# A change to a kernel

A Trainium2 kernel in raw Bass. Each change is traced through the code before it is run; then its result is given, and at the end why.

## The inputs

The reference program's inputs, by name, type and shape:

~~~text
x: float32 [8, 512, 256]
ctx_1024: float32 [8, 64, 256]
mask_BxSxS2_ff1: float32 [8, 512, 64]
L0_xattn_WQ: float32 [256, 256]
L0_xattn_bQ: float32 [256]
L0_xattn_WK: float32 [256, 256]
L0_xattn_bK: float32 [256]
L0_xattn_WV: float32 [256, 256]
L0_xattn_bV: float32 [256]
L0_xattn_Wp: float32 [256, 256]
L0_xattn_bp: float32 [256]
L0_ffn_W1: float32 [256, 1024]
L0_ffn_b1: float32 [1024]
L0_ffn_W2: float32 [1024, 256]
L0_ffn_b2: float32 [256]
L0_ffn_ln_gamma: float32 [256]
L0_ffn_ln_beta: float32 [256]
L0_ffn_Wr: float32 [256, 8]
L0_ffn_br: float32 [8]
~~~

## The kernel

This version passes the check below. Parts that the changes do not touch are left out, as marked.

~~~python
from contextlib import ExitStack
import concourse.bass as bass
from concourse import mybir
ALU = mybir.AluOpType
ACT = mybir.ActivationFunctionType
AX = mybir.AxisListType
F32 = mybir.dt.float32
F32R = mybir.dt.float32r
BF16 = mybir.dt.bfloat16
U16 = mybir.dt.uint16
U32 = mybir.dt.uint32
P = 128
# ... lines 13 to 19 left out
        self.handle, self.per = handle, per
    def at(self, batch, count=None):
        return batch * self.per + (self.per if count is None else count)
def build_program(nc, x, ctx_in, mask, WQ, bQ, WK, bK, WV, bV, Wp, bp,
                  W1, b1, W2, b2, gamma, beta, Wr, br, out):
    B, S, D = x.shape
    CT = ctx_in.shape[1]
    F = W1.shape[1]
    E = Wr.shape[1]
    H = 16
    DK = D // H
    NT = S // P
    DC = D // P
    FC = F // P
    HH = H // 2
    R = S // H
# ... lines 36 to 42 stand in the diff
        k = max(1, int(n * SPARSITY / 2))
        return n - k + 1 if top else k
    RANKS = [rank(D * F, s % 2 == 0) for s in range(4)]
    NS = len(RANKS)
    BIAS_N = [(slice(0, FC), F), (slice(FC, FC + DC), D)]
    WN = D * F // P
    ctx = ExitStack()
    def sb(name, shape, dt=F32):
        return ctx.enter_context(nc.sbuf_tensor(name, shape, dt))
    def sig(name, per=1):
        return Signal(ctx.enter_context(nc.semaphore(name)), per)
# ... lines 54 to 63 stand in the diff
        n = 1
        for d in shape:
            n *= d
        ap = region[:, start:start + n]
# ... lines 68 to 71 left out
    region_a = sb("region_a", [P, 6 * H * CT])
    region_b = sb("region_b", [P, 2 * WN])
    region_c = [sb(f"region_c_{n}", [P, 4 * S], F32R) for n in ("hi", "lo")]
    region_d = [sb(f"region_d_{n}", [P, DC * S], F32R) for n in ("hi", "lo")]
# ... lines 76 to 79 left out
    sc = view(region_a, 0, 2, H * CT)
    pr = view(region_a, 2 * H * CT, 2, H * CT)
    pT = view(region_a, 4 * H * CT, 2, G * P)
    wraw = view(region_b, 0, 2, WN)
    x2T = view(region_b, 0, DC, S)
    yT = view(region_b, DC * S, DC, S)
    g = view(region_b, 2 * DC * S, 4, S)
    wagain = view(region_a, 0, 2, WN)
    tier = view(region_a, 2 * WN, WN)
    cT = [view(r, 0, DC, B * CT) for r in region_c]
    kT = [view(r, DC * B * CT, DC, B * CT) for r in region_c]
    gs = [view(r, 0, 4, S) for r in region_c]
    wkv = [view(r, 0, 2, DC, D) for r in region_d]
    oT = [view(r, 0, DC, S) for r in region_d]
    ident = sb("ident", [P, P])
    ones = sb("ones", [P, P])
    ones_bf = sb("ones_bf", [P, 2], BF16)
    mhalf = sb("mhalf", [P, NT])
    epsb = sb("epsb", [P, NT])
    wqp = [sb(f"wqp_{n}", [P, 2, DC, D], F32R) for n in ("hi", "lo")]
    bq = sb("bq", [P, DC])
    rows = sb("rows", [P, 3, D])
    bkb, bvb, bpb = (rows[:, n, :] for n in range(3))
    w1s = [sb(f"w1_{n}", [P, DC * F], F32R) for n in ("hi", "lo")]
    w2s = [sb(f"w2_{n}", [P, FC * D], F32R) for n in ("hi", "lo")]
    bias = sb("bias", [P, 2, FC + DC])
# ... lines 106 to 119 left out
    seen = [sb(f"seen{n}", [P, F + D], BF16) for n in range(2)]
# ... lines 121 to 129 left out
    xa = sb("xa", [P, NT, D])
    x2 = sb("x2", [P, NT, D])
    keep = sb("keep", [P, NT, D])
    mk = sb("mk", [P, NT, CT])
# ... lines 134 to 136 left out
    rstd = [sb(f"rstd{n}", [P, NT]) for n in range(2)]
    nmean = [sb(f"nmean{n}", [P, NT]) for n in range(2)]
    shiftby = [sb(f"shiftby{n}", [P, NT]) for n in range(2)]
    rvar = sb("rvar", [P, NT])
    rrstd = sb("rrstd", [P, NT])
    carry = sb("carry", [P, 1])
    tick = sb("tick", [P, 1])
# ... lines 144 to 155 stand in the diff
    lmx = sb("lmx", [P, NT])
    s8 = sb("s8", [P, NT])
    s7 = sb("s7", [P, NT])
    p0 = sb("p0", [P, NT])
# ... lines 160 to 163 left out
    ld_row = [sem(f"ld_row_{n}") for n in ("bk", "bv", "bp")]
# ... lines 165 to 168 left out
    eye_ready = sem("eye_ready")
    proj_hi = [sem(f"proj_hi_{n}") for n in "qkvp"]
# ... lines 171 to 175 left out
    kv_biased = sem("kv_biased")
    kv_out = sem("kv_out")
    kk_in = sem("kk_in")
    k_turned = sem("k_turned")
# ... lines 180 to 185 stand in the diff
    route_sum = sem("route_sum")
    route_ready = sem("route_ready")
    key_ready = sem("key_ready")
    state_ready = sem("state_ready")
# ... lines 190 to 209 left out
    xr_in = sig("xr_in", 16 * CC)
# ... lines 211 to 213 left out
    k_in = sig("k_in", 16 * HH)
    q_out = sig("q_out", 2 * 16 * DC)
    q_in = sig("q_in", 2 * 16)
    ln = [dict(stats=sig(f"ln{n}_stats", NT), mean=sig(f"ln{n}_mean", NT), var=sig(f"ln{n}_var", 2),
               rstd=sig(f"ln{n}_rstd"), shift=sig(f"ln{n}_shift"), xhat=sig(f"ln{n}_xhat", NT)) for n in range(2)]
    xT_turned = sig("xT_turned")
# ... lines 220 to 222 left out
    q_hi = sig("q_hi", DC)
    q_lo = sig("q_lo", DC)
    s_product = sig("s_product", NT * DC)
    s_masked = sig("s_masked", NT * DC)
# ... lines 227 to 242 stand in the diff
    x2T_out = sig("x2T_out", 16)
    r_product = sig("r_product")
    r_var = sig("r_var", 3)
    r_rstd = sig("r_rstd")
    r_step = sig("r_step", 4)
# ... lines 248 to 250 left out
    ex = [dict(
        x2_hi=sig(f"e{e}_x2_hi"), x2_lo=sig(f"e{e}_x2_lo"),
        h_product=sig(f"e{e}_h_product", FC), gelu=sig(f"e{e}_gelu", FC),
# ... lines 254 to 262 left out
    def totals(k):
        return ps_m[:, 1, 2 * NS + k * NS:2 * NS + (k + 1) * NS]
    def half(k):
        return float(2 ** (BITS[0] - 1 - k) if k < BITS[0] else 2 ** (sum(BITS) - 1 - k))
    def after(b):
        return min(b + 1, B - 1)
    def three(eng, out_ap, a, b, first=True, last=True):
        eng.matmul(out_ap, a[0], b[0], start=first, stop=False)
        eng.matmul(out_ap, a[0], b[1], start=False, stop=False)
        return eng.matmul(out_ap, a[1], b[0], start=False, stop=last)
    turned_in = [ps_l] * (NT - 1) + [ps_y]
    def wait(eng, signal, batch, count=None):
        value = signal.at(batch, count)
        if value > 0:
            eng.wait_ge(signal.handle, value)
# ... lines 278 to 292 left out
    def _(sp):
        def load_x(b):
            wait(sp, ln[0]["xhat"], b - 1)
            sp.dma_start(xa[:], by_token(x[b])).then_inc(x_in.handle, 16)
        def load_residual(b):
            wait(sp, ln[1]["xhat"], b - 1)
            wait(sp, keep_in, b - 1)
            for cc in range(CC):
                sp.dma_start(x2[cc * R:(cc + 1) * R], by_query(x[b], cc)).then_inc(xr_in.handle, 16)
        def store_queries(b):
# ... lines 303 to 321 stand in the diff
            wait(sp, o_product, b - 1)
            for o in range(2):
                sp.dma_start(vbd[CT * o:CT * o + CT, :, DK * o:DK * o + DK],
                             v_scr[b].rearrange("t (c d) -> (t c) d", d=DK).rearrange("(g o k) d -> o k g d", k=CT, o=2)[o]).then_inc(v_in.handle, 16)
        def load_w(n, w):
            sp.dma_start(view(region_a, n * DC * D, DC, D), w.rearrange("(c p) n -> p c n", p=P)).then_inc(ld_w4[n], 16)
        def load_row(n, v):
            sp.dma_start(rows[:, n, :], v.rearrange("(a d) -> a d", a=1).to_broadcast([P, D])).then_inc(ld_row[n], 16)
        with nc.allow_non_contiguous_dma(reason="small vectors laid out by partition"):
# ... lines 331 to 337 left out
            for m in range(DC):
                sp.dma_start(bq[:, m:m + 1], bQ.rearrange("(c d a) -> d c a", d=DK, a=1)[m * (DK // DC):(m + 1) * (DK // DC)]).then_inc(ld_bq, 16)
            sp.dma_start(wraw[:, 0].rearrange("p (c f) -> p c f", c=DC), W1.rearrange("(c p) f -> p c f", p=P)).then_inc(ld_w, 16)
            sp.dma_start(bias[:, 0, 0:FC], b1.rearrange("(c p) -> p c", p=P)).then_inc(ld_w, 16)
            sp.dma_start(bias[:, 0, FC:FC + DC], b2.rearrange("(c p) -> p c", p=P)).then_inc(ld_w, 16)
# ... lines 343 to 345 left out
            sp.dma_start(brow[:, 0:F], b1.rearrange("(a d) -> a d", a=1).to_broadcast([P, F])).then_inc(ld_brow, 16)
            sp.dma_start(brow[:, F:F + D], b2.rearrange("(a d) -> a d", a=1).to_broadcast([P, D])).then_inc(ld_brow, 16)
# ... lines 348 to 350 left out
            sp.dma_start(brb[:], br.rearrange("(a e) -> a e", a=1).to_broadcast([P, E])).then_inc(ld_route, 16)
# ... lines 352 to 355 left out
        for b in range(B):
            sp.dma_start(kk[CT * (b % 2):CT * (b % 2) + CT, b // 2].rearrange("k (h d) -> k h d", d=DK),
                         k_scr[b].rearrange("t (c d) -> (t c) d", d=DK).rearrange("(h k) d -> k h d", k=CT)).then_inc(kk_in, 16)
        sp.wait_ge(kv_biased, 2 * KC)
        sp.dma_start(v_scr.rearrange("b t d -> (b t) d").rearrange("(k p) d -> p k d", p=P), kv[:, 1]).then_inc(kv_out, 16)
        store_queries(0)
# ... lines 362 to 373 stand in the diff
            sp.dma_start(acc_scr[b], acc[:].rearrange("p t d -> p (t d)")).then_inc(ex[0]["acc_io"].handle, 16)
        def body(i, rnd, first=False, last=False):
            if i + 2 < B:
# ... lines 377 to 382 left out
            else:
                wait(sp, o_product, i)
# ... lines 385 to 390 left out
            sp.dma_start(keep[:], x2[:]).then_inc(keep_in.handle, 16)
# ... lines 392 to 408 left out
        def store(b):
            wait(sp, s["mixed"], b)
            for cc in range(CC):
                sp.dma_start(by_query(out[b], cc), acc[cc * R:(cc + 1) * R, :, 0:D]).then_inc(s["out_io"].handle, 16)
# ... lines 413 to 422 left out
    def _(pe):
        def w_of(n, c, cols):
            return [w[:, n, c, cols] for w in wqp]
        def turn_queries_input(b):
            wait(pe, ln[0]["xhat"], b)
            wait(pe, ex[0]["mixed"], b - 3)
            for c in range(DC):
                for t in range(NT):
                    mm = pe.transpose(ps_y[:, c, t * P:(t + 1) * P], xh[0][:, t, c * P:(c + 1) * P], ident[:])
            mm.then_inc(xT_turned.handle, 1)
        def queries(b):
            wait(pe, xT_hi, b)
            wait(pe, xT_lo, b)
            for m in range(DC):
                for c in range(DC):
                    mm = three(pe, ps_y[:, m, :], w_of(0, c, slice(m * P, (m + 1) * P)),
                               [t[:, c, :] for t in xhT], c == 0, c == DC - 1)
                mm.then_inc(q_product.handle, 1)
        def scores(b, j):
            if j == 0:
# ... lines 443 to 455 stand in the diff
                wait(pe, pT_ready, b, j)
            else:
                wait(pe, q_lo, after(b))
                wait(pe, ex[0]["mixed"], b - 2)
            dst = turned_in[j]
            for n in range(G):
                mm = pe.transpose(dst[:, n // 4, (n % 4) * P:(n % 4 + 1) * P], pr[:, j % 2, n * P:(n + 1) * P], ident[:])
            mm.then_inc(p_turned.handle, 1)
        def values(b, j):
# ... lines 465 to 491 stand in the diff
            wait(pe, ln[1]["xhat"], b)
            wait(pe, x2_ready, b)
            for c in range(DC):
                for t in range(NT):
                    mm = pe.transpose(ps_s[:, c, t * P:(t + 1) * P], xh[1][:, t, c * P:(c + 1) * P], ident[:])
# ... lines 497 to 502 stand in the diff
                                   start=c == 0, stop=c == DC - 1)
            mm.then_inc(r_product.handle, 1)
        def hidden(e, b, f):
# ... lines 506 to 515 left out
            for c in range(DC):
                mm = three(pe, ps_l[:, f % 2, :], [w[:, c * F + f * P:c * F + (f + 1) * P] for w in w1s],
                           [t[:, c, :] for t in x2s], c == 0, c == DC - 1)
            mm.then_inc(s["h_product"].handle, 1)
        def output(e, b, f):
# ... lines 521 to 527 left out
            for m in range(DC):
                mm = three(pe, ps_y[:, m, :], [w[:, f * D + m * P:f * D + (m + 1) * P] for w in w2s],
                           [t[:, f % 4, :] for t in gs], f == 0, f == FC - 1)
            mm.then_inc(s["y_step"].handle, 1)
        def turn_y(e, b, dst):
# ... lines 533 to 535 left out
            for t in range(NT):
                for c in range(DC):
                    mm = pe.transpose(dst[:, t // 2, (t % 2) * D + c * P:(t % 2) * D + (c + 1) * P],
                                      yT[:, c, t * P:(t + 1) * P], ident[:])
            mm.then_inc(s["y_turned"].handle, 1)
        def count(k, pair):
            for s in (2 * pair, 2 * pair + 1):
                wait(pe, ind_ready, k, s + 1)
                for c in range(WN // P):
                    mm = pe.matmul(ps_m[:, 1, s:s + 1], ind[s % 2][:, c * P:(c + 1) * P], ones_bf[:, 0:1],
                                   start=c == 0, stop=c == WN // P - 1)
                mm.then_inc(ind_counted.handle, 1)
# ... lines 548 to 550 left out
        def keys_values(n, dst):
            pe.wait_ge(proj_lo[n + 1], 1)
            for k in range(KC):
                for c in range(DC):
                    mm = three(pe, dst[:, k // 2, (k % 2) * D:(k % 2) * D + D],
                               [t[:, c, k * P:(k + 1) * P] for t in cT], [w[:, n, c, :] for w in wkv],
                               c == 0, c == DC - 1)
                mm.then_inc(kv_product, 1)
# ... lines 559 to 563 left out
        pe.wait_ge(eye_ready, 1)
        for c in range(DC):
            for k in range(KC):
                mm = pe.transpose(ps_m[:, c, k * P:(k + 1) * P], ctxt[:, k, c * P:(c + 1) * P], ident[:])
        mm.then_inc(ctx_turned, 1)
        pe.wait_ge(ctx_lo, 1)
        keys_values(0, ps_s)
# ... lines 571 to 575 left out
        for c in range(DC):
            for k in range(KC):
                mm = pe.transpose(ps_s[:, c, k * P:(k + 1) * P], kk[:, k, c * P:(c + 1) * P], ident[:])
        mm.then_inc(k_turned, 1)
# ... lines 580 to 583 left out
        for c in range(DC):
            mm = pe.matmul(ps_m[:, 0, 0:E], ones[:], bw[:, c, :], start=c == 0, stop=c == DC - 1)
        mm.then_inc(route_sum, 1)
        pe.wait_ge(proj_lo[3], 1)
        pe.wait_ge(k_lo, 1)
        scores(0, 0)
        scores(0, 1)
        scores(0, 2)
        pe.wait_ge(route_ready, 1)
# ... lines 593 to 604 stand in the diff
            values(i, 1)
            count(k, 1)
            turn_probs(i, 2)
            turn_probs(i, 3)
            total(k)
            values(i, 2)
# ... lines 611 to 615 left out
            def o(f):
                if not first:
                    output(0, i - 1, f)
# ... lines 619 to 625 stand in the diff
            project(i)
            count(k + 1, 1)
            h(3)
# ... lines 629 to 644 left out
            if not last:
                scores(i + 1, 0)
# ... lines 647 to 650 left out
            if not last:
                scores(i + 1, 1)
            o(6)
            o(7)
            if not last:
                scores(i + 1, 2)
# ... lines 657 to 669 left out
        def last_expert():
            expert_alone(0, B - 1)
            turn_y(0, B - 1, ps_s)
# ... lines 673 to 676 left out
        for b in range(1, B):
            expert_alone(1, b, lambda: turn_y(1, b - 1, ps_m))
        turn_y(1, B - 1, ps_m)
    @block.scalar
    def _(act):
        def high_queries_input(b):
            wait(act, xT_turned, b)
            wait(act, q_product, b - 1)
            act.activation(xhT[0][:], ps_y[:], ACT.Copy).then_inc(xT_hi.handle, 1)
        def high_queries(b):
            wait(act, q_out, b - 1)
            for m in range(DC):
                wait(act, q_product, b, m + 1)
                act.activation(qn[0][:, m, :], ps_y[:, m, :], ACT.Identity, bias=bq[:, m:m + 1]).then_inc(q_hi.handle, 1)
        def probs(b, j):
            wait(act, s_shifted, b, j + 1)
            wait(act, p_turned, b if j >= 2 else b - 1, j - 1 if j >= 2 else j + 3)
            act.activation(pr[:, j % 2, :], sc[:, j % 2, :], ACT.Exp).then_inc(p_exp.handle, 1)
        def turned(b, j):
# ... lines 696 to 703 stand in the diff
            wait(act, x2_turned, b)
            wait(act, x2T_out, b - 1)
            wait(act, r_product, b - 1)
            wait(act, ex[0]["x2_lo"], b - 1)
            act.activation(x2T, ps_s[:], ACT.Copy).then_inc(x2T_ready.handle, 1)
        def router_exp(b):
            wait(act, r_step, b)
            act.activation(lt[:], lg[:], ACT.Exp).then_inc(r_exp.handle, 1)
        def gelu(e, b, f):
            s = ex[e]
            wait(act, s["h_product"], b, f + 1)
            wait(act, s["g_lo"], b if f >= 4 else b - 1, f - 3 if f >= 4 else f + 5)
            act.activation(g[:, f % 4, :], ps_l[:, f % 2, :], ACT.Gelu_apprx_tanh,
                           bias=bias[:, e, f:f + 1]).then_inc(s["gelu"].handle, 1)
            wait(act, s["y_step"], b if f >= 4 else b - 1, f - 3 if f >= 4 else f + 5)
            act.activation(gs[0][:, f % 4, :], ps_l[:, f % 2, :], ACT.Gelu_apprx_tanh,
                           bias=bias[:, e, f:f + 1]).then_inc(s["g_hi"].handle, 1)
        def bias_y(e, b):
# ... lines 722 to 724 left out
            for m in range(DC):
                act.activation(yT[:, m, :], ps_y[:, m, :], ACT.Identity,
                               bias=bias[:, e, FC + m:FC + m + 1]).then_inc(s["y_biased"].handle, 1)
# ... lines 728 to 731 left out
        def order_bias(c):
            if c == 0:
                act.wait_ge(brow_abs, 2)
            part = slice(0, F) if c < FC else slice(F, F + D)
            row = brow[:, part]
            if c:
                act.wait_ge(bias_order, 2 * min(c, DC) + max(c - DC, 0) if c < FC else 2 * (c - FC))
            act.activation(seen[1][:, part], row, ACT.Sign, bias=sabs[:, c:c + 1], scale=-1.0,
# ... lines 740 to 745 stand in the diff
        act.wait_ge(k_turned, 1)
        act.activation(kT[0], ps_s[:], ACT.Copy).then_inc(k_hi, 1)
# ... lines 748 to 753 stand in the diff
            turned(i, 0)
            if not last:
                high_queries_input(i + 1)
# ... lines 757 to 761 left out
            turned(i, 2)
            turned(i, 3)
            if not first:
# ... lines 765 to 776 stand in the diff
                gelu(0, i - 1, 6)
                gelu(0, i - 1, 7)
            high_x2(i)
            router_exp(i)
            if not last:
                probs(i + 1, 0)
            if not first:
# ... lines 784 to 789 stand in the diff
        def last_expert():
            for f in range(FC):
                gelu(0, B - 1, f)
# ... lines 793 to 798 left out
        for b in range(B):
            for f in range(FC):
                gelu(1, b, f)
            bias_y(1, b)
    @block.gpsimd
    def _(pool):
        pool.memset(ident[:], 0.0).then_inc(consts_ready, 1)
        pool.wait_ge(consts_ready, 1)
        pool.affine_select(out=ident[:], in_=ident[:], compare_op=ALU.not_equal, fill=1.0, base=0,
                           pattern=[[-1, P]], channel_multiplier=1).then_inc(eye_ready, 1)
        pool.memset(ones[:], 1.0).then_inc(consts_ready, 1)
        pool.memset(ones_bf[:], 1.0).then_inc(consts_ready, 1)
# ... lines 811 to 837 stand in the diff
            pool.tensor_tensor(m, m, mx[:, j % 2, :].unsqueeze(2).to_broadcast([P, H, CT]), ALU.subtract).then_inc(s_shifted.handle, 1)
        def router_rsqrt(b):
            wait(pool, r_step, b - 1, 1)
            pool.tensor_tensor(rvar[:], rstd[1][:], rstd[1][:], ALU.mult).then_inc(r_var.handle, 1)
            wait(pool, r_var, b, 1)
            pool.tensor_tensor(rvar[:], rvar[:], mv[1][:, :, 1], ALU.mult).then_inc(r_var.handle, 1)
            wait(pool, r_var, b, 2)
# ... lines 845 to 879 stand in the diff
            router_rsqrt(i)
            if not last:
                shift(i + 1, 0)
            if not first:
                low_part(0, i - 1, FC - 1)
            if not last:
# ... lines 886 to 892 stand in the diff
            for f in range(FC):
                low_part(0, B - 1, f)
        pipeline(body, lambda: None, last_expert)
    @block.vector
    def _(dve):
        def split(dst, src, hi_signal, hi_value, lo_signal):
            dve.tensor_copy(dst[0], src).then_inc(hi_signal, 1)
            dve.wait_ge(hi_signal, hi_value)
            dve.tensor_tensor(dst[1], src, dst[0].bitcast(F32), ALU.subtract).then_inc(lo_signal, 1)
        def stats(n, b, src):
            s = ln[n]
            for t in range(NT):
                dve.bn_stats(stat[:, t, :], src[:, t, :]).then_inc(s["stats"].handle, 1)
# ... lines 906 to 910 left out
            dve.tensor_scalar(var[n][:], mv[n][:, :, 1], EPS, None, ALU.add).then_inc(s["var"].handle, 1)
            dve.tensor_scalar(nmean[n][:], mv[n][:, :, 0], -1.0, None, ALU.mult).then_inc(s["var"].handle, 1)
        def low_queries_input(b):
            wait(dve, xT_hi, b)
            dve.tensor_tensor(xhT[1][:], ps_y[:], xhT[0][:].bitcast(F32), ALU.subtract).then_inc(xT_lo.handle, 1)
        def low_queries(b):
            for m in range(DC):
                wait(dve, q_hi, b, m + 1)
                dve.scalar_tensor_tensor(qn[1][:, m, :], ps_y[:, m, :], bq[:, m:m + 1], qn[0][:, m, :].bitcast(F32),
                                         ALU.add, ALU.subtract).then_inc(q_lo.handle, 1)
        def low_x2(b):
            wait(dve, ex[0]["x2_hi"], b)
            dve.tensor_tensor(x2s[1][:], x2T, x2s[0][:].bitcast(F32), ALU.subtract).then_inc(ex[0]["x2_lo"].handle, 1)
        def mask_scores(b, j):
            m = sc[:, j % 2, :].rearrange("p (h k) -> p h k", k=CT)
            if j == 0:
                wait(dve, mask_in, b)
            wait(dve, p_exp, b if j >= 2 else b - 1, j - 1 if j >= 2 else j + 3)
            for n in range(DC):
                wait(dve, s_product, b, DC * j + n + 1)
                dve.tensor_tensor(m[:, n * HH:(n + 1) * HH], ps_s[:, n, :].rearrange("p (h k) -> p h k", k=CT),
                                  mk[:, j, :].unsqueeze(1).to_broadcast([P, HH, CT]), ALU.mult).then_inc(s_masked.handle, 1)
# ... lines 933 to 956 stand in the diff
                dve.tensor_tensor(half_x2, ps_s[:, n, :], half_x2, ALU.add).then_inc(x2_ready.handle, 1)
            wait(dve, x2_ready, b)
        def split_x2(b):
# ... lines 960 to 965 left out
        def over(ap):
            return ap.unsqueeze(2).to_broadcast([P, NT, E])
        def logits(b):
            wait(dve, r_product, b)
            wait(dve, r_rstd, b)
            dve.tensor_tensor(lg[:], ps_m[:, 0, 0:NT * E].rearrange("p (t e) -> p t e", e=E), over(rrstd[:]), ALU.mult).then_inc(r_step.handle, 1)
            wait(dve, r_step, b, 1)
            dve.tensor_tensor(lg[:], lg[:], rc[:].unsqueeze(1).to_broadcast([P, NT, E]), ALU.add).then_inc(r_step.handle, 1)
            wait(dve, r_step, b, 2)
            dve.tensor_reduce(lmx[:], lg[:], AX.X, ALU.max).then_inc(r_step.handle, 1)
            wait(dve, r_step, b, 3)
            dve.tensor_tensor(lg[:], lg[:], over(lmx[:]), ALU.subtract).then_inc(r_step.handle, 1)
        def probabilities(b):
            wait(dve, r_exp, b)
            dve.tensor_reduce(s8[:], lt[:], AX.X, ALU.add).then_inc(r_sum.handle, 1)
            dve.tensor_reduce(s7[:], lt[:, :, 1:E], AX.X, ALU.add).then_inc(r_sum.handle, 1)
            wait(dve, r_sum, b, 2)
            dve.reciprocal(s8[:], s8[:]).then_inc(r_sum.handle, 1)
            wait(dve, r_sum, b)
            wait(dve, ex[0]["acc_io"], b - 1)
            dve.tensor_tensor(p0[:], lt[:, :, 0], s8[:], ALU.mult).then_inc(r_probs.handle, 1)
            dve.tensor_tensor(acc[:, :, D], s7[:], s8[:], ALU.mult).then_inc(r_probs.handle, 1)
        def mix(e, b, src):
# ... lines 989 to 995 left out
            for t in range(NT):
                weight = p0[:, t:t + 1] if e == 0 else acc[:, t, D:D + 1]
                base = keep[:, t, :] if e == 0 else acc[:, t, 0:D]
                dve.scalar_tensor_tensor(acc[:, t, 0:D], src[:, t // 2, (t % 2) * D:(t % 2) * D + D], weight, base,
                                         ALU.mult, ALU.add).then_inc(s["mixed"].handle, 1)
# ... lines 1001 to 1009 left out
        def counts(k):
            wait(dve, lower_step, k - 1)
            dve.tensor_scalar(lower[:], cand[:], -half(k) / 2 if half(k) > 1 else 0.0, None, ALU.add).then_inc(lower_step.handle, 1)
            wait(dve, ind_counted, k)
            wait(dve, total_ready, k - 1)
            dve.tensor_copy(cnt[:], ps_m[:, 1, 0:NS]).then_inc(cnt_ready.handle, 1)
        def decide(k):
# ... lines 1017 to 1020 left out
            dst = cand if half(k) > 1 else prefix
            dve.scalar_tensor_tensor(dst[:], fail[:, k, :], half(k), lower[:], ALU.mult, ALU.add).then_inc(cand_step.handle, 1)
        def rank_bias(c):
            if c == 0:
                dve.wait_ge(brow_abs, 2)
            part = slice(0, F) if c < FC else slice(F, F + D)
            row = brow[:, part]
            if c:
                dve.wait_ge(bias_upto, 2 * min(c, DC) + max(c - DC, 0) if c < FC else 2 * (c - FC))
            dve.tensor_scalar(seen[0][:, part], row, sabs[:, c:c + 1], None, ALU.is_le, ALU.add,
                              accum_out=upto[:, c:c + 1]).then_inc(bias_upto, 1)
        def start_round(bits):
            dve.memset(cand[:], float(2 ** (bits - 1) - 1)).then_inc(state_ready, 1)
        def second_round():
# ... lines 1035 to 1037 left out
            for n in range(2):
                dve.wait_ge(key_ready, 4 + 2 * n)
                for s in range(2):
                    dve.tensor_scalar(ind[s][:].bitcast(U16), key[:, n, :], prefix[:, 2 * n + s:2 * n + s + 1], 65535.0,
                                      ALU.not_equal, ALU.mult).then_inc(key_mark, 1)
# ... lines 1043 to 1047 left out
            first = ps_m[:, 1, 2 * NS:2 * NS + BITS[0] * NS].rearrange("p (k s) -> p k s", s=NS)
            dve.tensor_tensor(fcnt[:], first, fail[:, 0:BITS[0], :], ALU.mult).then_inc(state_ready, 1)
            dve.wait_ge(state_ready, NS + 2)
            dve.tensor_reduce(below[:], fcnt[:].rearrange("p k s -> p s k"), AX.X, ALU.max).then_inc(state_ready, 1)
            dve.wait_ge(state_ready, NS + 3)
            dve.tensor_tensor(ranks[:], ranks[:], below[:], ALU.subtract).then_inc(state_ready, 1)
# ... lines 1054 to 1061 left out
            decide(k)
        def split_projection(n, dst):
            dve.wait_ge(ld_w4[n], 16)
            src = stage[:, n * DC * D:(n + 1) * DC * D].rearrange("p (c d) -> p c d", d=D)
# ... lines 1066 to 1076 stand in the diff
            for k in range(KC):
                dve.wait_ge(kv_product, n * KC + 2 * (k // 2) + 2)
                dve.tensor_tensor(kv[:, n, k, :], src[:, k // 2, (k % 2) * D:(k % 2) * D + D], row, ALU.add).then_inc(kv_biased, 1)
        split_projection(1, [w[:, 0] for w in wkv])
        dve.wait_ge(ctx_hi, 1)
        dve.tensor_tensor(cT[1], ps_m[:], cT[0].bitcast(F32), ALU.subtract).then_inc(ctx_lo, 1)
        split_projection(2, [w[:, 1] for w in wkv])
        wait(dve, x_in, 0)
        stats(0, 0, xa)
        split_projection(0, [w[:, 0] for w in wqp])
        bias_context(0, ps_s, bkb)
        split_projection(3, [w[:, 1] for w in wqp])
# ... lines 1089 to 1094 stand in the diff
        dve.wait_ge(ld_brow, 32)
        dve.tensor_scalar(brow[:].bitcast(U32), brow[:].bitcast(U32), 0x7FFFFFFF, None, ALU.bitwise_and).then_inc(brow_abs, 1)
        dve.tensor_scalar(sabs[:].bitcast(U32), bias[:, 0, :].bitcast(U32), 0x7FFFFFFF, None, ALU.bitwise_and).then_inc(brow_abs, 1)
        for s, r in enumerate(RANKS):
            dve.memset(ranks[:, s:s + 1], float(r)).then_inc(state_ready, 1)
# ... lines 1100 to 1104 left out
        dve.tensor_tensor(kT[1], ps_s[:], kT[0].bitcast(F32), ALU.subtract).then_inc(k_lo, 1)
# ... lines 1106 to 1111 left out
        for c in range(DC):
            dve.tensor_scalar(bw[:, c, :], wr[:, c, :], bet[:, c:c + 1], None, ALU.mult).then_inc(route_w, 1)
            dve.tensor_scalar(gw[:, c, :], wr[:, c, :], gam[:, c:c + 1], None, ALU.mult).then_inc(route_w, 1)
        wait(dve, x_in, 1)
        stats(0, 1, xa)
        step(AHEAD - 1, 0)
        dve.wait_ge(route_sum, 1)
        dve.tensor_tensor(rc[:], ps_m[:, 0, 0:E], brb[:], ALU.add).then_inc(route_ready, 1)
        mask_scores(0, 0)
        mask_scores(0, 1)
        mask_scores(0, 2)
# ... lines 1123 to 1145 stand in the diff
            compare(k + 1, 1, rnd)
            counts(k + 1)
            add_residual(i)
            stats(1, i, x2)
# ... lines 1150 to 1156 left out
            if more:
                wait(dve, x_in, i + 2)
                stats(0, i + 2, xa)
# ... lines 1160 to 1173 left out
        def perturb(dst, w, mag, tr, s, done):
# ... lines 1175 to 1180 left out
            done_then(dve.tensor_scalar(tr, mag, limit[:, s:s + 1], -2.0, ALU.is_ge, ALU.mult))
            done_then(dve.scalar_tensor_tensor(tr, mag, limit[:, s + 1:s + 2], tr, ALU.is_le, ALU.add))
            done_then(dve.tensor_scalar(tr, tr, -1.0, SCALE, ALU.max, ALU.mult))
            dve.scalar_tensor_tensor(dst, tr, 1.0, w, ALU.add, ALU.mult).then_inc(done, 1)
        def perturb_bias():
            dve.wait_ge(bias_upto, FC + DC)
            dve.wait_ge(bias_order, FC + DC)
            for part, n in BIAS_N:
                dve.tensor_scalar(bfac[:, 0, part], upto[:, part], float(rank(n, True)), -2.0, ALU.is_ge, ALU.mult).then_inc(bias_step, 1)
            dve.tensor_tensor(order[:], order[:], upto[:], ALU.subtract).then_inc(bias_step, 1)
            dve.wait_ge(bias_step, 3)
            for part, n in BIAS_N:
                dve.scalar_tensor_tensor(bfac[:, 1, part], order[:, part], float(rank(n, False) - n), bfac[:, 0, part],
                                         ALU.is_lt, ALU.add).then_inc(bias_step, 1)
            dve.wait_ge(bias_step, 5)
            dve.tensor_scalar(bfac[:, 0], bfac[:, 1], -1.0, SCALE, ALU.max, ALU.mult).then_inc(bias_step, 1)
            dve.wait_ge(bias_step, 6)
            dve.scalar_tensor_tensor(bias[:, 1], bfac[:, 0], 1.0, bias[:, 0], ALU.add, ALU.mult).then_inc(pb_ready, 1)
        def last_expert():
# ... lines 1200 to 1214 left out
            mix(0, B - 1, ps_s)
        pipeline(body, second_round, last_expert)
        def perturbed_expert(b, first=False):
# ... lines 1218 to 1220 left out
            for f in range(FC):
                if f == 2 and not first:
                    mix(1, b - 1, ps_m)
                wait(dve, s["g_hi"], b, f + 1)
                wait(dve, s["y_step"], b if f >= 4 else b - 1, f - 3 if f >= 4 else f + 5)
                dve.tensor_tensor(gs[1][:, f % 4, :], g[:, f % 4, :], gs[0][:, f % 4, :].bitcast(F32), ALU.subtract).then_inc(s["g_lo"].handle, 1)
# ... lines 1227 to 1229 left out
        mix(1, B - 1, ps_m)
# ... lines 1231 to 1234 left out
def kernel(**inputs):
# ... lines 1236 to 1240 left out
    for name in _INS:
        a = np.ascontiguousarray(inputs[name])
        arrays["in_" + name] = a
        args.append(nc.dram_tensor("in_" + name, a.shape, mybir.dt.from_np(a.dtype), kind="ExternalInput").ap())
    args.append(nc.dram_tensor("out_x", inputs["x"].shape, F32, kind="ExternalOutput").ap())
    build_program(nc, *args)
    return run_bass_kernel_spmd(nc, [arrays], core_ids=[0]).results[0]["out_x"]
~~~

## The check

Each version is built for the chip and then run in the instruction-level simulator with its race detector on. The run must end, and the outputs must be finite and agree with the reference within bounds. A version can fail by a data race, a semaphore race, a deadlock, NaN or inf, wrong values, a read of memory that it has not written, or a refusal by the build. The simulator fills memory that was never written with NaN and refuses most reads of bytes that still belong to an earlier tile.

## Change 1, to the kernel above

~~~diff
--- before.py
+++ after.py
@@ -36,7 +36,7 @@
     C = S // R
     CC = C // NT
     G = H // 2
-    VW = 2 * DK + 2
+    HG = H // 4
     KC = B * CT // P
     assert (P, DC, R * C, HH * DK, 2 * CT, HH * CT) == (128, 2, S, P, P, 512)
     def rank(n, top):
@@ -54,10 +54,10 @@
     def sem(name):
         return ctx.enter_context(nc.semaphore(name))
     ps_s, ps_l, ps_y, ps_m = (ctx.enter_context(nc.psum_tensor(f"ps_{n}", [P, 2, 512], F32)) for n in "slym")
-    q_scr = nc.dram_tensor("q_scr", [2, B, H, DK, C, R], F32, kind="Internal").ap()
+    q_scr = nc.dram_tensor("q_scr", [B, H, 2, DK, C, R], F32, kind="Internal").ap()
     v_scr = nc.dram_tensor("v_scr", [B, CT, D], F32, kind="Internal").ap()
     k_scr = nc.dram_tensor("k_scr", [B, CT, D], F32, kind="Internal").ap()
-    kh_scr = nc.dram_tensor("kh_scr", [B, P, 2 * DC * CT], F32, kind="Internal").ap()
+    kh_scr = nc.dram_tensor("kh_scr", [B, 4 * DK, HG, 2, CT], F32, kind="Internal").ap()
     xt_scr = nc.dram_tensor("xt_scr", [B, P, DC * S], F32, kind="Internal").ap()
     acc_scr = nc.dram_tensor("acc_scr", [B, P, NT * (D + 1)], F32, kind="Internal").ap()
     def view(region, start, *shape):
@@ -144,12 +144,15 @@
     xh = [sb(f"xh{n}", [P, NT, D]) for n in range(2)]
     xhT = [sb(f"xhT_{n}", [P, DC, S], F32R) for n in ("hi", "lo")]
     qn = [sb(f"qn_{n}", [P, DC, S], F32R) for n in ("hi", "lo")]
-    qs = [sb(f"qs_{n}", [P, DC, S], F32R) for n in ("hi", "lo")]
-    kbd = sb("kbd", [P, 2, DC, HH, CT], F32R)
-    vbd = sb("vbd", [P, G, VW])
+    qs = sb("qs", [P, HG, S], F32R)
+    kbd = sb("kbd", [P, HG, 2, 4 * CT], F32R)
+    vbd = sb("vbd", [P, G, 2 * DK])
+    one_row = sb("one_row", [P, P], F32R)
+    bp_hi = sb("bp_hi", [P, D], F32R)
+    bp_row = sb("bp_row", [P, D], F32R)
     mx = sb("mx", [P, 2, H])
+    den = sb("den", [P, 2, H])
     rs = sb("rs", [P, 2, H])
-    on = sb("on", [P, NT, D])
     x2s = [sb(f"x2s_{n}", [P, DC, S], F32R) for n in ("hi", "lo")]
     lg = sb("lg", [P, NT, E])
     lt = sb("lt", [P, NT, E])
@@ -180,6 +183,8 @@
     k_hi = sem("k_hi")
     k_lo = sem("k_lo")
     kh_out = sem("kh_out")
+    bp_step = sem("bp_step")
+    bp_ready = sem("bp_ready")
     w_hi = sem("w_hi")
     w_lo = sem("w_lo")
     route_w = sem("route_w")
@@ -227,16 +232,15 @@
     s_max = sig("s_max", NT)
     s_shifted = sig("s_shifted", NT)
     p_exp = sig("p_exp", NT)
+    p_sum = sig("p_sum", NT)
+    p_recip = sig("p_recip", NT)
+    p_scaled = sig("p_scaled", NT)
     p_turned = sig("p_turned", NT)
     pT_ready = sig("pT_ready", NT)
     o_product = sig("o_product", NT)
-    o_recip = sig("o_recip", NT)
-    o_norm = sig("o_norm", NT)
-    o_turned = sig("o_turned")
     oT_hi = sig("oT_hi")
     oT_lo = sig("oT_lo")
     a_product = sig("a_product", 2)
-    xr_biased = sig("xr_biased")
     x2_ready = sig("x2_ready", 2)
     x2_turned = sig("x2_turned")
     x2T_ready = sig("x2T_ready")
@@ -303,19 +307,21 @@
             for n, split in enumerate((q_hi, q_lo)):
                 wait(sp, split, b)
                 for m in range(DC):
-                    sp.dma_start(q_scr[n, b].rearrange("h d c r -> (d c) h r")[m * P:(m + 1) * P],
+                    sp.dma_start(q_scr[b, :, n].rearrange("h d c r -> (d c) h r")[m * P:(m + 1) * P],
                                  qn[n][:, m, :].rearrange("p (h r) -> p h r", r=R).bitcast(F32)).then_inc(q_out.handle, 16)
         def load_queries(b):
             wait(sp, q_out, b)
             wait(sp, s_product, b - 1)
             for n in range(2):
-                sp.dma_start(qs[n][:].bitcast(F32),
-                             q_scr[n, b].rearrange("h d c r -> (h d) (c r)").rearrange("(m p) s -> p m s", p=P)).then_inc(q_in.handle, 16)
+                sp.dma_start(qs[:, 2 * n:2 * n + 2].bitcast(F32),
+                             q_scr[b, 8 * n:8 * n + 8].rearrange("(g h) n d c r -> (h n d) g (c r)", h=4)).then_inc(q_in.handle, 16)
         def load_context(b):
             wait(sp, s_product, b - 1)
-            for h in range(HH):
-                sp.dma_start(kbd[DK * h:DK * h + DK, :, :, h, :].rearrange("p n c k -> p (n c) k").bitcast(F32),
-                             kh_scr[b, DK * h:DK * h + DK].rearrange("p (n k) -> p n k", k=CT)).then_inc(k_in.handle, 16)
+            for h in range(4):
+                for n in range(2):
+                    row = (2 * h + n) * DK
+                    sp.dma_start(kbd[row:row + DK, :, :, CT * h:CT * h + CT].rearrange("p g n k -> p (g n) k").bitcast(F32),
+                                 kh_scr[b, DK * h:DK * h + DK].rearrange("d g n k -> d (g n) k")).then_inc(k_in.handle, 16)
             wait(sp, s_masked, b - 1)
             for cc in range(CC):
                 sp.dma_start(mk[cc * R:(cc + 1) * R], by_query(mask[b], cc)).then_inc(mask_in.handle, 16)
@@ -362,12 +368,13 @@
         sp.wait_ge(k_lo, 1)
         for n in range(2):
             for c in range(DC):
-                sp.dma_start(kh_scr.rearrange("b p (n c k) -> n c p b k", n=2, c=DC)[n, c],
-                             kT[n][:, c].rearrange("p (b k) -> p b k", k=CT).bitcast(F32)).then_inc(kh_out, 16)
+                for a in range(2):
+                    sp.dma_start(kh_scr[:, :, 2 * c + a, n].rearrange("b p k -> p b k"),
+                                 kT[n][64 * a:64 * a + 64, c].rearrange("p (b k) -> p b k", k=CT).bitcast(F32)).then_inc(kh_out, 16)
         load_queries(0)
-        sp.wait_ge(kh_out, 16 * 2 * DC)
+        sp.wait_ge(kh_out, 16 * 2 * 2 * DC)
         sp.wait_ge(kv_out, 32)
-        sp.wait_ge(eye_ready, 5)
+        sp.wait_ge(eye_ready, 3)
         load_context(0)
         def put_expert(b):
             wait(sp, ex[0]["mixed"], b)
@@ -443,13 +450,16 @@
                 wait(pe, q_in, b)
                 wait(pe, k_in, b)
                 wait(pe, x2T_ready, b - 1)
-            for m in range(DC):
-                if j:
-                    wait(pe, s_masked, b, DC * (j - 1) + m + 1)
-                three(pe, ps_s[:, m, :], [t[:, m, j * P:(j + 1) * P] for t in qs],
-                      [kbd[:, n, m].rearrange("p h k -> p (h k)") for n in range(2)]).then_inc(s_product.handle, 1)
+            for g4 in range(HG):
+                if j and g4 % 2 == 0:
+                    wait(pe, s_masked, b, DC * (j - 1) + g4 // 2 + 1)
+                dst = ps_s[:, g4 // 2, (g4 % 2) * 4 * CT:(g4 % 2 + 1) * 4 * CT]
+                pe.matmul(dst, qs[:, g4, j * P:(j + 1) * P], kbd[:, g4, 0], start=True, stop=False)
+                mm = pe.matmul(dst, qs[:, g4, j * P:(j + 1) * P], kbd[:, g4, 1], start=False, stop=True)
+                if g4 % 2:
+                    mm.then_inc(s_product.handle, 1)
         def turn_probs(b, j):
-            wait(pe, p_exp, b, j + 1)
+            wait(pe, p_scaled, b, j + 1)
             if j == 0:
                 wait(pe, ex[0]["g_hi"], b - 2)
             elif j < NT - 1:
@@ -465,27 +475,22 @@
             wait(pe, pT_ready, b, j + 1)
             if j == 0:
                 wait(pe, v_in, b)
-                wait(pe, r_step, b - 1, 1)
-            else:
-                wait(pe, o_norm, b, j)
+                wait(pe, s_masked, b)
             for n in range(G):
-                mm = pe.matmul(ps_m[:, 0, n * VW:(n + 1) * VW], pT[:, j % 2, n * P:(n + 1) * P], vbd[:, n, :],
-                               start=True, stop=True)
+                quarter = 32 * (n % 4)
+                mm = pe.matmul(ps_s[quarter:quarter + 32, n // 4, j * P:(j + 1) * P], vbd[:, n, :],
+                               pT[:, j % 2, n * P:(n + 1) * P], start=True, stop=True)
             mm.then_inc(o_product.handle, 1)
-        def turn_output(b):
-            wait(pe, o_norm, b)
-            wait(pe, s_masked, b)
-            for c in range(DC):
-                for t in range(NT):
-                    mm = pe.transpose(ps_s[:, c, t * P:(t + 1) * P], on[:, t, c * P:(c + 1) * P], ident[:])
-            mm.then_inc(o_turned.handle, 1)
         def project(b):
             wait(pe, oT_hi, b)
             wait(pe, oT_lo, b)
+            if b == 0:
+                pe.wait_ge(bp_ready, 4)
             for t in range(NT):
+                dst = ps_s[:, t // 2, (t % 2) * D:(t % 2) * D + D]
+                pe.matmul(dst, one_row[:], bp_row[:], start=True, stop=False)
                 for c in range(DC):
-                    mm = three(pe, ps_s[:, t // 2, (t % 2) * D:(t % 2) * D + D],
-                               [o[:, c, t * P:(t + 1) * P] for o in oT], w_of(1, c, slice(0, D)), c == 0, c == DC - 1)
+                    mm = three(pe, dst, [o[:, c, t * P:(t + 1) * P] for o in oT], w_of(1, c, slice(0, D)), False, c == DC - 1)
                 if t % 2:
                     mm.then_inc(a_product.handle, 1)
         def turn_x2(b):
@@ -497,6 +502,7 @@
             mm.then_inc(x2_turned.handle, 1)
         def router(b):
             wait(pe, x2T_ready, b)
+            wait(pe, r_step, b - 1, 1)
             for t in range(NT):
                 for c in range(DC):
                     mm = pe.matmul(ps_m[:, 0, t * E:(t + 1) * E], x2T[:, c, t * P:(t + 1) * P], gw[:, c, :],
@@ -593,12 +599,12 @@
         def body(i, rnd, first=False, last=False):
             k = step_of(i, rnd)
             more = i + 2 < B
+            scores(i, 3)
             turn_probs(i, 0)
-            scores(i, 3)
-            values(i, 0)
             if not last:
                 turn_queries_input(i + 1)
             turn_probs(i, 1)
+            values(i, 0)
             count(k, 0)
             if not last:
                 queries(i + 1)
@@ -619,7 +625,6 @@
             h(0)
             values(i, 3)
             h(1)
-            turn_output(i)
             count(k + 1, 0)
             h(2)
             o(0)
@@ -696,8 +701,15 @@
             wait(act, p_turned, b, j + 1)
             wait(act, o_product, b if j >= 2 else b - 1, j - 1 if j >= 2 else j + 3)
             act.activation(pT[:, j % 2, :], turned_in[j][:].rearrange("p a b -> p (a b)"), ACT.Copy).then_inc(pT_ready.handle, 1)
+        def normalise(n, b, src):
+            s = ln[n]
+            wait(act, s["shift"], b)
+            wait(act, xT_turned if n == 0 else x2_turned, b - 1)
+            for t in range(NT):
+                act.activation(xh[n][:, t, :], src[:, t, :], ACT.Identity, bias=shiftby[n][:, t:t + 1],
+                               scale=rstd[n][:, t:t + 1]).then_inc(s["xhat"].handle, 1)
         def high_output(b):
-            wait(act, o_turned, b)
+            wait(act, o_product, b)
             wait(act, a_product, b - 1)
             act.activation(oT[0], ps_s[:], ACT.Copy).then_inc(oT_hi.handle, 1)
         def copy_x2(b):
@@ -740,6 +752,7 @@
                            accum_out=order[:, c:c + 1]).then_inc(bias_order, 1)
         act.wait_ge(ctx_turned, 1)
         act.activation(cT[0], ps_m[:], ACT.Copy).then_inc(ctx_hi, 1)
+        normalise(0, 0, xa)
         high_queries_input(0)
         act.wait_ge(ld_bq, 16 * DC)
         high_queries(0)
@@ -748,6 +761,7 @@
         act.wait_ge(ld_w, 64)
         for n, ws in enumerate((w1s, w2s)):
             act.activation(ws[0][:], wraw[:, n, :], ACT.Copy).then_inc(w_hi, 1)
+        normalise(0, 1, xa)
         probs(0, 0)
         probs(0, 1)
         def body(i, rnd, first=False, last=False):
@@ -765,12 +779,14 @@
                 gelu(0, i - 1, 0)
             high_output(i)
             if not first:
-                for f in range(1, 5):
+                for f in range(1, 4):
                     gelu(0, i - 1, f)
+            normalise(1, i, x2)
             if first:
                 act.wait_ge(w_lo, 2)
                 act.wait_ge(key_ready, 4)
             else:
+                gelu(0, i - 1, 4)
                 gelu(0, i - 1, 5)
             copy_x2(i)
             if not first:
@@ -784,6 +800,8 @@
                 bias_y(0, i - 1)
             if not last:
                 probs(i + 1, 1)
+            if i + 2 < B:
+                normalise(0, i + 2, xa)
             order_bias(i)
             if i < DC:
                 order_bias(FC + i)
@@ -811,27 +829,23 @@
         pool.memset(mhalf[:], -0.5).then_inc(consts_ready, 1)
         pool.memset(epsb[:], EPS).then_inc(consts_ready, 1)
         pool.memset(vbd[:], 0.0).then_inc(eye_ready, 1)
-        pool.wait_ge(eye_ready, 2)
-        root = float(DK) ** 0.5
-        pool.memset(vbd[0:CT, :, 2 * DK:2 * DK + 1], root).then_inc(eye_ready, 1)
-        pool.wait_ge(eye_ready, 3)
-        pool.memset(vbd[CT:P, :, 2 * DK + 1:2 * DK + 2], root).then_inc(eye_ready, 1)
-        pool.wait_ge(eye_ready, 4)
-        pool.memset(kbd[:].rearrange("p n c h k -> p (n c h k)").bitcast(F32), 0.0).then_inc(eye_ready, 1)
+        pool.memset(kbd[:].rearrange("p g n k -> p (g n k)").bitcast(F32), 0.0).then_inc(eye_ready, 1)
+        pool.memset(one_row[:].bitcast(F32), 0.0).then_inc(bp_step, 1)
+        pool.memset(bp_row[:].bitcast(F32), 0.0).then_inc(bp_step, 1)
+        pool.wait_ge(bp_step, 2)
+        for n, row in enumerate((0, 32)):
+            pool.memset(one_row[row:row + 1, :].bitcast(F32), 1.0).then_inc(bp_ready, 1)
+            pool.wait_ge(bp_ready, n + 1)
         def rsqrt(n, b):
             s = ln[n]
             wait(pool, s["var"], b)
             pool.tensor_tensor(rstd[n][:], var[n][:], mhalf[:], ALU.pow).then_inc(s["rstd"].handle, 1)
             wait(pool, s["rstd"], b)
             pool.tensor_tensor(shiftby[n][:], nmean[n][:], rstd[n][:], ALU.mult).then_inc(s["shift"].handle, 1)
-        def normalise(n, b, src):
-            s = ln[n]
-            wait(pool, s["shift"], b)
-            wait(pool, xT_turned if n == 0 else x2_turned, b - 1)
-            pool.tensor_tensor(tick[:], mhalf[:, 0:1], mhalf[:, 0:1], ALU.add)
-            for t in range(NT):
-                pool.tensor_scalar(xh[n][:, t, :], src[:, t, :], rstd[n][:, t:t + 1], shiftby[n][:, t:t + 1],
-                                   ALU.mult, ALU.add).then_inc(s["xhat"].handle, 1)
+        def scale(b, j):
+            wait(pool, p_recip, b, j + 1)
+            m = pr[:, j % 2, :].rearrange("p (h k) -> p h k", k=CT)
+            pool.tensor_tensor(m, m, rs[:, j % 2, :].unsqueeze(2).to_broadcast([P, H, CT]), ALU.mult).then_inc(p_scaled.handle, 1)
         def shift(b, j):
             wait(pool, s_max, b, j + 1)
             m = sc[:, j % 2, :].rearrange("p (h k) -> p h k", k=CT)
@@ -845,35 +859,28 @@
             pool.tensor_tensor(rvar[:], rvar[:], epsb[:], ALU.add).then_inc(r_var.handle, 1)
             wait(pool, r_var, b)
             pool.tensor_tensor(rrstd[:], rvar[:], mhalf[:], ALU.pow).then_inc(r_rstd.handle, 1)
-        def bias_residual(b):
-            wait(pool, xr_in, b)
-            for t in range(NT):
-                i = pool.tensor_tensor(x2[:, t, :], x2[:, t, :], bpb, ALU.add)
-            i.then_inc(xr_biased.handle, 1)
         def low_part(e, b, f):
             s = ex[e]
             wait(pool, s["g_hi"], b, f + 1)
             wait(pool, s["y_step"], b if f >= 4 else b - 1, f - 3 if f >= 4 else f + 5)
             pool.tensor_tensor(gs[1][:, f % 4, :], g[:, f % 4, :], gs[0][:, f % 4, :].bitcast(F32), ALU.subtract).then_inc(s["g_lo"].handle, 1)
         rsqrt(0, 0)
-        normalise(0, 0, xa)
         for n, ws in enumerate((w1s, w2s)):
             pool.wait_ge(w_hi, n + 1)
             pool.tensor_tensor(ws[1][:], wraw[:, n, :], ws[0][:].bitcast(F32), ALU.subtract).then_inc(w_lo, 1)
         rsqrt(0, 1)
-        normalise(0, 1, xa)
-        pool.wait_ge(ld_row[2], 16)
         shift(0, 0)
         shift(0, 1)
         shift(0, 2)
         def body(i, rnd, first=False, last=False):
+            scale(i, 0)
             shift(i, 3)
-            bias_residual(i)
+            for j in range(1, NT):
+                scale(i, j)
             if not first:
                 for f in range(3):
                     low_part(0, i - 1, f)
             rsqrt(1, i)
-            normalise(1, i, x2)
             if not first:
                 for f in range(3, FC - 1):
                     low_part(0, i - 1, f)
@@ -886,7 +893,6 @@
                 shift(i + 1, 1)
             if i + 2 < B:
                 rsqrt(0, i + 2)
-                normalise(0, i + 2, xa)
             if not last:
                 shift(i + 1, 2)
         def last_expert():
@@ -933,24 +939,17 @@
             wait(dve, s_masked, b, DC * (j + 1))
             wait(dve, s_shifted, b if j >= 2 else b - 1, j - 1 if j >= 2 else j + 3)
             dve.tensor_reduce(mx[:, j % 2, :], m, AX.X, ALU.max).then_inc(s_max.handle, 1)
-        def normalise_output(b, j):
-            o = ps_m[:, 0, 0:G * VW].rearrange("p (g v) -> p g v", v=VW)
-            wait(dve, o_product, b, j + 1)
-            dve.reciprocal(rs[:, j % 2, :].rearrange("p (g o) -> p g o", o=2), o[:, :, 2 * DK:VW]).then_inc(o_recip.handle, 1)
-            wait(dve, o_recip, b, j + 1)
-            if j == 0:
-                wait(dve, o_turned, b - 1)
-            for a in range(2):
-                i = dve.tensor_tensor(
-                    on[:, j, :].rearrange("p (g v) -> p g v", v=2 * DK)[:, :, a * DK:(a + 1) * DK],
-                    o[:, :, a * DK:(a + 1) * DK],
-                    rs[:, j % 2, :].rearrange("p (g o) -> p g o", o=2)[:, :, a:a + 1].to_broadcast([P, G, DK]), ALU.mult)
-            i.then_inc(o_norm.handle, 1)
+        def sum_probs(b, j):
+            wait(dve, p_exp, b, j + 1)
+            dve.tensor_reduce(den[:, j % 2, :], pr[:, j % 2, :].rearrange("p (h k) -> p h k", k=CT), AX.X, ALU.add).then_inc(p_sum.handle, 1)
+            wait(dve, p_sum, b, j + 1)
+            wait(dve, p_scaled, b if j >= 2 else b - 1, j - 1 if j >= 2 else j + 3)
+            dve.reciprocal(rs[:, j % 2, :], den[:, j % 2, :]).then_inc(p_recip.handle, 1)
         def low_output(b):
             wait(dve, oT_hi, b)
             dve.tensor_tensor(oT[1], ps_s[:], oT[0].bitcast(F32), ALU.subtract).then_inc(oT_lo.handle, 1)
         def add_residual(b):
-            wait(dve, xr_biased, b)
+            wait(dve, xr_in, b)
             for n in range(2):
                 wait(dve, a_product, b, n + 1)
                 half_x2 = x2[:, 2 * n:2 * n + 2, :].rearrange("p t d -> p (t d)")
@@ -1066,11 +1065,12 @@
             if n == 0:
                 src = src.rearrange("p c (h d) -> p c d h", d=DK)
                 dst = [w.rearrange("p c (d h) -> p c d h", d=DK) for w in dst]
+            by = 1.0 if n < 3 else float(DK) ** -0.5
             for c in range(DC):
-                dve.tensor_copy(dst[0][:, c], src[:, c]).then_inc(proj_hi[n], 1)
+                dve.tensor_scalar(dst[0][:, c], src[:, c], by, None, ALU.mult).then_inc(proj_hi[n], 1)
             dve.wait_ge(proj_hi[n], DC)
             for c in range(DC):
-                i = dve.tensor_tensor(dst[1][:, c], src[:, c], dst[0][:, c].bitcast(F32), ALU.subtract)
+                i = dve.scalar_tensor_tensor(dst[1][:, c], src[:, c], by, dst[0][:, c].bitcast(F32), ALU.mult, ALU.subtract)
             i.then_inc(proj_lo[n], 1)
         def bias_context(n, src, row):
             dve.wait_ge(ld_row[n], 16)
@@ -1089,6 +1089,11 @@
         low_queries_input(0)
         low_queries(0)
         bias_context(1, ps_l, bvb)
+        dve.wait_ge(ld_row[2], 16)
+        dve.tensor_copy(bp_hi[:], bpb).then_inc(bp_step, 1)
+        dve.wait_ge(bp_step, 3)
+        dve.tensor_copy(bp_row[0:1, :], bpb[0:1, :]).then_inc(bp_ready, 1)
+        dve.tensor_tensor(bp_row[32:33, :], bpb[32:33, :], bp_hi[32:33, :].bitcast(F32), ALU.subtract).then_inc(bp_ready, 1)
         dve.wait_ge(ld_w, 64)
         for n in range(2):
             dve.tensor_scalar(key[:, n, :], halfword(wraw[:, n, :], 1), 0x7FFF, None, ALU.bitwise_and).then_inc(key_ready, 1)
@@ -1123,23 +1128,23 @@
         def body(i, rnd, first=False, last=False):
             k = step_of(i, rnd)
             more = i + 2 < B
+            sum_probs(i, 0)
             mask_scores(i, 3)
-            normalise_output(i, 0)
+            sum_probs(i, 1)
             compare(k, 0, rnd)
             if not last:
                 low_queries_input(i + 1)
+            sum_probs(i, 2)
             compare(k, 1, rnd)
-            normalise_output(i, 1)
             if not last:
                 low_queries(i + 1)
+            sum_probs(i, 3)
             counts(k)
             decide(k)
             if first:
                 for n in range(2):
                     dve.tensor_copy(key[:, 2 + n, :], halfword(wraw[:, n, :], 0)).then_inc(key_ready, 1)
             compare(k + 1, 0, rnd)
-            normalise_output(i, 2)
-            normalise_output(i, 3)
             if not first:
                 probabilities(i - 1)
             low_output(i)
~~~

### Trace

1. Hunks in order.
- Constants: `VW` goes, `HG = H // 4` = 4 arrives.
- DRAM: `q_scr` becomes [B,H,2,DK,C,R] and `kh_scr` [B,64,4,2,CT].
- SBUF: `qs`, `kbd`, `vbd` reshaped; `one_row`, `bp_hi`, `bp_row`, `den` new; `on` gone.
- Semaphores: `bp_step`, `bp_ready`, `p_sum`, `p_recip`, `p_scaled` new; `o_recip`, `o_norm`, `o_turned`, `xr_biased` gone.
- SP: q and k scratch DMAs, `kh_out` count, `eye_ready` 3.
- PE: `scores` with two matmuls per group; `turn_probs` on `p_scaled`; `values` into `ps_s`; `turn_output` gone; bias matmul in `project`; `router` waits `r_step`; body reordered.
- ACT: `normalise` moves here; `high_output` waits `o_product`.
- Pool: memsets, `scale`; `bias_residual` gone.
- DVE: `sum_probs`, weight scale, bias rows, body order.

2. Query layout. CT = 64, DK = 16, S = 512, R = 32, C = 16. The load `"(g h) n d c r -> (h n d) g (c r)"` has strides h = 2·16·512, n = 16·512, d = 512, so it merges to 128 rows. Row (2h+n)·16+d of slot 2n'+g holds head 8n'+4g+h. The store writes `q_scr[b, :, n]` as (d c) h r; d stride 512 and c stride 32 merge. DMA counts stay 2·DC and 2, matching `q_out` and `q_in`.

3. Key layout. `kh_scr[:, :, 2 * c + a, n]` takes kT partitions 64a..64a+63 of chunk c: head 8c+4a+h is group 2c+a, row 16h+d. `load_context` puts it at row (2h+n)·16 and column 64h, for both row halves. The two matmuls give (q_hi+q_lo)·k_hi and (q_hi+q_lo)·k_lo. `k_in` is 16·HH = 128, and 4·2 DMAs give 128. `kh_out`: 2·2·2 DMAs, wait 128. Off-block entries of `kbd` come from the pool memset; `eye_ready` is raised by affine_select, vbd, kbd = 3, as SP awaits.

4. Scores in PSUM. g4 = 0,1 fill bank 0 at columns 0 and 256; g4 = 2,3 fill bank 1. The second group's start clears the bank's bits, but the first group has already finished, and bits rather than data are cleared. For j=1, g4=0 the wait is `s_masked` 1 of the batch, g4=2 waits 2; for j=3, 5 and 6. Each bank is read out before it is overwritten. Heads land in order for `mask_scores`.

5. Values. Output [32, 128] at partition 32·(n%4), bank n//4, columns jP. n=5, o=1: head 11, chunk 1, partition 32+16+d = 48+d, which equals (11%8)·16+d. Starts 0/32/64/96 are legal column tiles by the Trainium skill's TensorE page, and each matmul is a complete group. Could DVE still read `ps_s`? `wait(pe, s_masked, b)` at j=0 demands all 8 mask increments. Next readers are `high_output` after `o_product` b whole and `low_output` after `oT_hi`; `project` awaits both splits. No bank is shared in time.

6. The old `r_step` wait in `values` guarded ps_m bank 0. The only body writer of that part is now `router`, which carries `wait(pe, r_step, b - 1, 1)`. Counts use bank 1.

7. Softmax buffers. `scale` rewrites `pr` in place after `p_recip`, which follows the sum read through `p_sum`. `probs` refills the slot after `p_turned` j-2, which follows `p_scaled`. `rs`: `sum_probs` j=0 awaits `p_scaled` (b-1, 3), j=2 awaits (b, 1), the slot's previous reader. `den` j: `p_exp` j follows `p_turned` j-2, hence `p_recip` j-2. Slots are safe.

8. Is there a cycle at the body head? PE `scores(i,3)` needs masks of j=2, issued in the preceding body. DVE `sum_probs(i,0)` needs p_exp 1, already issued by ACT. Pool `scale(i,0)` follows, then `shift(i,3)` needs `mask_scores(i,3)`, which needs p_exp 2, s_shifted 2 (already behind p_exp 2) and the PE product. Pool then scales j=1, and `turn_probs(i,1)` runs. `sum_probs(i,2)` needs `probs(i,2)`, which needs p_turned 1 and shift 3. `sum_probs(i,3)` needs shift 4 and p_turned 2. `count(k,1)` comes after both on PE. ACT lines 757-761 are unseen, but neither probs call before or after `high_queries` closes a loop: `low_queries_input` precedes `sum_probs(i,2)` and `low_queries` precedes `sum_probs(i,3)`.

9. Does `normalise` on ACT stall? `normalise(1, i, x2)` sits after gelu 3. It needs `rsqrt(1,i)`, placed after low_part 0..2, then DVE stats, then `project(i)`. PE reaches project after h(2), o(0); these need gelu 0..2 at most. h(3) follows `count(k+1,1)`, fed by DVE. No dependence on gelu 4. `normalise(0, i+2, xa)` needs `rsqrt(0,i+2)` after `shift(i+1,1)`, with `probs(i+1,1)` already behind on ACT. At the start `normalise(0,1)` needs w_hi 2 for the pool, raised just before it.

10. `rstd` and `shiftby` are now read on ACT and rewritten by pool `rsqrt`, whose only wait on another engine is `var`. Does something order the read of b-1? For n=0, `load_x` waits xhat b-1, stats wait x_in, then var. For n=1, `load_residual` waits xhat b-1, `add_residual` waits `xr_in`, then stats. The chain holds both ways.

11. `bp_step` has mixed producers: two pool memsets and DVE's `bp_hi` copy. Could the pool's wait for 2 be met by one memset plus DVE? The DVE copy comes after `low_queries_input(0)`, which waits xT_hi, from PE's transposes, from ACT's xhat 0, from pool `rsqrt(0,0)`, which stands after that wait and after `bp_ready` 2. So DVE's increments cannot come early, and 3 and 4 are unambiguous.

12. Bias maths: row 0 gives the rounded bias and row 32 the remainder, all other rows zero. The subtract has both SBUF inputs at partition 32, one quadrant. `project` starts with that matmul and continues with `False`. `xr_in` now gates `add_residual` directly.

13. The sqrt(DK) factor left the denominator; `by` = 0.25 for n=3, the Wp weights, with the low part `src*by - hi`. The bias is unscaled on both versions. Equal values.

14. Space: `on` frees 4096 bytes per partition; one_row 512, bp_hi 1024, bp_row 1024, den 128 use less. `qs` and `kbd` keep their sizes.

15. Pool constants: `rsqrt` reads `mhalf` after waits on later memsets (`bp_ready` 2), so the removed eye_ready waits are replaced.

16. Weighing: no fault stands. The riskiest new access is `rsqrt` overwriting `rstd` read by ACT, closed by `wait(sp, ln[1]["xhat"], b - 1)` and its ln[0] twin; next is `bp_step`, closed by pool `rsqrt(0,0)` standing after the pool's wait for 2 and DVE's copy standing after `low_queries_input(0)`, which depends on that `rsqrt`. The unseen lines leave some residue. The forecast is a pass.

Verdict before the run: it passes the check (chance of passing: 80 in 100).

### Result

The version passed the check. It also gave the right result on a Trainium2 chip.

## Why change 1 passed

A near version failed with a data race:

~~~text
RaceCondition: Serialization hazard (Pool instruction with Q7 core 0 writing SBUF partitions 32-47 then Pool instruction with Q7 core 2 writing SBUF partitions 32-47): the earlier instruction is Pool instruction #17 and engine Pool is only synchronized with Pool instructions through #15 when the current instruction issues; two Q7 cores both reading, or both writing, the same 16 SBUF partitions at the same time can corrupt data and hang the Pool engine (seen on trn2 hardware). Make the Pool engine wait for the earlier instruction's completion before it issues the current one.
Earlier instruction:
[cut]
~~~

From that version to this one:

~~~diff
--- before.py
+++ after.py
@@ -834,6 +834,7 @@
         pool.memset(bp_row[:].bitcast(F32), 0.0).then_inc(bp_step, 1)
         pool.wait_ge(bp_step, 2)
-        for row in (0, 32):
+        for n, row in enumerate((0, 32)):
             pool.memset(one_row[row:row + 1, :].bitcast(F32), 1.0).then_inc(bp_ready, 1)
+            pool.wait_ge(bp_ready, n + 1)
         def rsqrt(n, b):
             s = ln[n]
~~~

The easiest place to break is the Pool setup of `one_row`. `pool.memset(one_row[row:row + 1, :]...)` with `row` = 32 starts at partition 32, so Q7 core 0 serves partitions 32-47. The next Pool compute instruction, `rsqrt(0, 0)`, writes `rstd[n][:]` from partition 0, where partitions 32-47 belong to core 2. The bytes differ, but the 16 partitions are the same.

The Trainium skill's GPSIMD page adds that consecutive Pool instructions are no barrier between cores.

In the near version nothing between the row-32 memset and `rsqrt` waits on that memset; `wait(pool, s["var"], b)` follows DVE work. Its message (core 0 then core 2, instruction #17, synchronized only through #15) likely names this pair, with #15 likely the `bp_row` memset covered by `pool.wait_ge(bp_step, 2)`. Here `pool.wait_ge(bp_ready, n + 1)` reaches 2 before `rsqrt`. The removed setup had the same shape, and `pool.wait_ge(eye_ready, 4)` protected it after the memset of `vbd[CT:P...]`.

DVE also raises `bp_ready`, but only after `low_queries_input(0)`, whose `xT_hi` wait depends on the layer norm that needs `rsqrt(0, 0)`. So the two Pool waits are met only by Pool's memsets.

The trace in hindsight. The forecast was right. Step 11 came nearest: it places `rsqrt(0,0)` after `bp_ready` 2, and its chain also keeps DVE's increments away from Pool's waits. But no step asks which Q7 core serves a memset starting at partition 32, so the risk shown by the near run was never closed; step 16 ranks other accesses. Steps 8 and 9 rest partly on left-out lines: ACT's calls, and the waits in `hidden` and `output`. The result settles the doubt over a cycle for this version, and the chip run gave the right result.

To carry over. When a change adds a Pool instruction whose operand starts at a partition other than 0, check that a wait or an explicit drain on Pool covers its completion before a Pool instruction with another start accesses the same 16 partitions in the same direction (both reading, or both writing), even in a different buffer.
